# A change to a kernel

A Trainium2 kernel in raw Bass. Each change is traced through the code before it is run; then its result is given, and at the end why.

## The inputs

From the reference program:

~~~python
kernel_name = 'mk_xattn_seq_d2_seqx_r4_b05c26'
~~~

The reference program's inputs, by name, type and shape:

~~~text
x: float32 [16, 512, 256]
ctx_1024: float32 [16, 1601, 256]
mask_BxSxS2_ik1: int32 [16, 512, 1601]
mask_1xS2_bf0: bool [1, 1601]
L0_xattn_Wq: float32 [256, 256]
L0_xattn_bq: float32 [256]
L0_xattn_Wk: float32 [256, 256]
L0_xattn_bk: float32 [256]
L0_xattn_Wv: float32 [256, 256]
L0_xattn_bv: float32 [256]
L0_xattn_Wo: float32 [256, 256]
L0_xattn_bo: float32 [256]
L0_xattn_ln_g: float32 [256]
L0_xattn_ln_b: float32 [256]
L1_xattn_m_norm_w: float32 [256]
L1_xattn_in_proj_w: float32 [256, 1288]
L1_xattn_conv_w: float32 [768, 4]
L1_xattn_conv_b: float32 [768]
L1_xattn_dt_bias: float32 [8]
L1_xattn_A_log: float32 [8]
L1_xattn_D_skip: float32 [8]
L1_xattn_gnorm_w: float32 [512]
L1_xattn_out_proj_w: float32 [512, 256]
L1_xattn_ca_ln_w: float32 [256]
L1_xattn_ca_ln_b: float32 [256]
L1_xattn_Wq: float32 [256, 256]
L1_xattn_Wk: float32 [256, 256]
L1_xattn_Wv: float32 [256, 256]
L1_xattn_Wo: float32 [256, 256]
~~~

## The kernel

This version passes the check below. Parts that the changes do not touch are left out, as marked.

~~~python
from contextlib import ExitStack
import concourse.bass as bass
from concourse import mybir
F32 = mybir.dt.float32
BF16 = mybir.dt.bfloat16
F32R = mybir.dt.float32r
I32 = mybir.dt.int32
U8 = mybir.dt.uint8
ALU = mybir.AluOpType
ACT = mybir.ActivationFunctionType
AX = mybir.AxisListType
P = 128
H0, HD0 = 16, 16
H1, HD1 = 8, 32
GH = 4
G0, G1 = H0 // GH, H1 // GH
NG = G0 + G1
HM, PD, NS = 8, 64, 128
DI = HM * PD
TAPS = 4
MASKED = -(2.0 ** 100)
PADDED = -(2.0 ** 120)
EPS = 1e-5
NPART = 3
TERMS = ((0, 0), (0, 1), (1, 0), (1, 1), (0, 2), (2, 0))
KROWS = len(TERMS) * HD0
SROWS = KROWS + NPART
TERMS1 = ((0, 0), (1, 0), (0, 1))
NPART1 = 2
KROWS1 = len(TERMS1) * HD1
MROW1 = KROWS1 + NPART
SROWS1 = MROW1 + 1 + NPART1
ATANH = [1.0 / n for n in (17, 15, 13, 11, 9, 7, 5, 3)]
def xattn_mamba(nc, x, xt, ctxt, mask, maskt, mask1, wq0, bq0, wk0, bk0, wv0, bv0, wo0, bo0, ln_g, ln_b,
                norm_w, w_in, conv_w, conv_b, dt_bias, a_log, d_skip, gnorm_w, w_out, ca_w, ca_b,
                wq1, wk1, wv1, wo1, out):
    B, T, D = x.shape
    S = ctxt.shape[2]
    QT = T // P
    DT = D // P
    KT = -(-S // P)
    SP = KT * P
    LAST = S - (KT - 1) * P
    SE = S + S % 2
    NCHUNK = -(-SE // 512)
    CW = -(-SE // (2 * NCHUNK)) * 2
    CHUNKS = [(c, min(CW, SE - c)) for c in range(0, SE, CW)]
    KCH = [(c, min(CW, S - c)) for c in range(0, S, CW)]
    NC = len(CHUNKS)
    VW = HD0 + 1
    VROW = H0 * VW + 32 - VW
    PAIRED = [min(c, SE - CW) for c in range(0, SE, CW)]
    RAW = GH * QT * NC
    NENT = G0 * (RAW + 1) + NC + 1
    NCOUNT = G0 * (RAW + 1)
    UNITS = GH * QT * NC // 2
    NENT1 = G1 * UNITS + 1
    NPJ0 = DT + NC + NC + KT
    NPJ = 2 * NPJ0
    NPIECE = QT * NC + KT + 1
    NCH = 2 * DI // P // 2 + 2
    XT = DI // P
    DCONST = 16
    LEAD = 1
    NLOAD = 23
    NRELOAD = 3
    NCONST = 16
    NROWS = GH + 1 + 3 * G1 + G0 - 1
    SPN = 7 + len(ATANH) + 2
    CORDER = [XT, XT + 1] + list(range(XT))
    with ExitStack() as ctx:
        def sb(name, shape, dt):
            return ctx.enter_context(nc.sbuf_tensor(name, shape, dt))
        def sem(name):
            return ctx.enter_context(nc.semaphore(name))
# ... lines 76 to 99 left out
        after = sb("after", [P, P], F32)
# ... lines 101 to 119 left out
        mrow1 = [sb(f"mrow1_{g}", [NPART1 * 16, P], F32R) for g in range(G1)]
# ... lines 121 to 126 left out
        def at(name, shape, dt):
            n = 1
            for s in shape[1:]:
                n *= s
            off = place[0]
            place[0] += -(-n * (2 if dt is BF16 else 4) // 32) * 32
            return nc.alloc_sbuf_tensor_at(name, shape, dt, offset=off)
# ... lines 134 to 151 left out
        def at_offset(name, shape, dt, off):
            return nc.alloc_sbuf_tensor_at(name, shape, dt, offset=off)
        def by_head(ap):
            return ap.rearrange("p (h n) -> p h n", h=GH)
        KS = [at_offset("KS0", [P, GH, SP], BF16, k_first)]
        QS = [at_offset("QS0", [P, GH, T], BF16, q_first)]
        KS += [by_head(kst[:, i, :].bitcast(BF16)) for i in range(G0 - 1)]
        QS += [by_head(qst[:, i, :].bitcast(BF16)) for i in range(G0 - 1)]
        KS1 = [by_head(kst[:, 2 * g:2 * g + 2, :].rearrange("p a n -> p (a n)")) for g in range(G1)]
        QS1 = [by_head(qst[:, 2 * g:2 * g + 2, :].rearrange("p a n -> p (a n)")) for g in range(G1)]
        base = place[0]
        PR = at("PR", [P, 2, GH, T], F32)
# ... lines 164 to 181 left out
        GM = at("GM", [P, P], F32)
# ... lines 183 to 198 left out
        krows = nc.dram_tensor("const_krows", (3, GH * SP), BF16, kind="Internal").ap()
        krows1 = nc.dram_tensor("const_krows1", (3, GH * SP), F32, kind="Internal").ap()
        ps = ctx.enter_context(nc.psum_tensor("ps", [P, 8, 512], F32))
# ... lines 202 to 220 left out
        s_k1pad = sem("s_k1pad")
# ... lines 222 to 229 left out
        s_mrow1 = sem("s_mrow1")
        s_mload1 = [sem(f"s_mload1_{g}") for g in range(G1)]
# ... lines 232 to 240 left out
        s_pv = sem("s_pv")
# ... lines 242 to 249 left out
        s_xb = sem("s_xb")
# ... lines 251 to 254 left out
        s_rstd = sem("s_rstd")
# ... lines 256 to 308 left out
        s_xst1 = sem("s_xst1")
        s_xn1 = sem("s_xn1")
        s_fin = sem("s_fin")
        s_out = sem("s_out")
        def alone(eng):
            eng.nop(nofuse=True)
        PJ = []
        for layer in range(2):
            q = [(layer, "q", i) for i in range(DT)]
            k = [[(layer, "k", (i, c)) for c in range(NC)] for i in range(DT)]
            v = [(layer, "v", i) for i in range(KT)]
            if layer == 0:
                FRONT, BACK, V0 = q + k[0], k[1], v
                PJ += FRONT + BACK + V0
            else:
                SECOND, LASTQ = k[0] + v[:KT - 3] + k[1] + v[KT - 3:], q
                PJ += SECOND + LASTQ
        pj_index = {item: n for n, item in enumerate(PJ)}
        K1 = [item for item in SECOND if item[1] == "k"]
        rest_index = {item: n for n, item in enumerate(K1 + FRONT + BACK)}
        NREST, NREST0 = len(rest_index), len(FRONT + BACK)
        def rests(b, item):
            if item[0] == 0:
                return b * NREST + rest_index[item] - len(K1)
            return b * NREST + rest_index[item] + NREST0
        BACK_AT = (8, 13, 18, 23)
        pj_bank = {}
        for n, item in enumerate(FRONT):
            pj_bank[item] = 6 + n % 2
        for item in V0:
            pj_bank[item] = 7
        for n, item in enumerate(SECOND):
            pj_bank[item] = 6 + n % 2
        for n, item in enumerate(LASTQ):
            pj_bank[item] = n % 2
        ENTRIES = []
        for gi in range(G0):
# ... lines 346 to 359 left out
        SLOTS = 6
        FIRST1 = ENTRIES.index(("raw", 1, 0))
        CUTS = [(0, 61, 0, KT - 1)], [(61, FIRST1, 2, 4), (FIRST1, FIRST1 + 48, 5, KT - 1)], \
# ... lines 363 to 376 left out
        BACK_STEPS = {t: [ENTRIES[e][2] for slot in range(SLOTS) for e in beside[1].get((t, slot), ())
# ... lines 378 to 381 left out
        NSETS = 3
        assert len(ENTRIES1) == NENT1
        def raw1_place(k):
            h, i, c = k // (QT * NC // 2), k // (NC // 2) % QT, k % (NC // 2)
            return h, i, c, (PAIRED[2 * c], PAIRED[2 * c + 1])
        OUT_BANK = [0, 1, 3, 2]
        STACK = [2 * len(TERMS) * 16 + (16 if gi == 0 else 0) for gi in range(G0)]
        STACK1 = len(TERMS1) * 16
        NMX = 4
        PIECES = [(0, i, c, n) for i in range(QT) for c, n in KCH]
        PIECES += [(1, i, 0, T) for i in range(KT - 1)] + [(1, KT - 1, 0, T // 2), (1, KT - 1, T // 2, T // 2)]
        assert len(PIECES) == NPIECE and NPIECE % 2 == 0
        HALF = NPIECE // 2
        PIECE1, PIECE2, PIECE3 = 2, 10, 14
        def piece_dram(b, piece):
            kind, i, c, n = piece
            if kind == 0:
                return mask[b, i * P:(i + 1) * P, c:c + n], P, n
            rows = P if i < KT - 1 else LAST
            return maskt[b, i * P:i * P + rows, c:c + n], rows, n
        FRONT_EVERY = 7
        V_LN = (KT - 4) * 3 // 4 + 1
        V_IN = KT - 4 - V_LN
        block = ctx.enter_context(nc.Block())
        @block.sync
        def _(sp):
            nload = 0
            for dst, src in (
                (wq0_s[:, :, :], wq0.rearrange("(k p) n -> p k n", p=P)),
# ... lines 411 to 439 left out
            for j in range(GH):
                sp.dma_start(wo0_s[32 * j:32 * j + HD0, :, :],
                             wo0.rearrange("(g j d) n -> j d g n", j=GH, d=HD0)[j]).then_inc(s_w, 16)
            def load_pieces(b, bnext, lo, hi, first):
                for n in range(lo, hi):
                    src, rows, w = piece_dram(bnext, PIECES[n])
                    if not first or n >= 2:
                        sp.wait_ge(s_conv, n - 1 if first else (b + 1) * NPIECE + n - 1)
                        alone(sp)
                    sp.dma_start(stage[0:rows, n % 2, 0:w], src).then_inc(s_stage[n % 2], 16)
            def load_ctx(bnext):
                sp.dma_start(ctxs[:, :, :], ctxt[bnext].rearrange("(k p) n -> p k n", p=P)).then_inc(s_ctx, 16)
            def load_xt(bnext):
                sp.dma_start(xt_s, xt[bnext].rearrange("(k p) n -> p k n", p=P)).then_inc(s_xt, 16)
            def stack(b, gi):
                p0, blk = 64 * (gi % 2), gi // 2
                sp.wait_ge(s_slot, b * G0 + gi + 1)
                alone(sp)
                if gi == 0:
                    sp.dma_start(KS[0][KROWS:SROWS, :, :], krows.rearrange("r (h s) -> r h s", h=GH))\
                        .then_inc(s_stack[0], 16)
                for n, (kpart, qpart) in enumerate(TERMS):
                    sp.dma_start(KS[gi][HD0 * n:HD0 * (n + 1), :, 0:S], khl[p0:p0 + 64, kpart, 0:S])\
                        .then_inc(s_stack[gi], 16)
                for n, (kpart, qpart) in enumerate(TERMS):
                    sp.dma_start(QS[gi][HD0 * n:HD0 * (n + 1), :, :], qhl[p0:p0 + 64, blk, qpart, :])\
                        .then_inc(s_stack[gi], 16)
            def maxima_row(b, gi):
                sp.wait_ge(s_mrow, b * G0 + gi + 1)
                alone(sp)
                sp.dma_start(QS[gi][KROWS:SROWS, :, :], mrow[gi % 2][:, :]).then_inc(s_mload[gi], 16)
            def stack_k1(b, g):
                sp.wait_ge(s_restfree, rests(b, K1[NC * (g + 1) - 1]) + 1)
                alone(sp)
                for n, (kpart, qpart) in enumerate(TERMS1):
                    sp.dma_start(f(KS1[g][HD1 * n:HD1 * (n + 1), :, 0:S]), f(khl1[:, kpart, 0:S])).then_inc(s_k1[g], 16)
            def stack_q1(b, g):
                sp.wait_ge(s_q1, b * DT + g + 1)
                alone(sp)
                for n, (kpart, qpart) in enumerate(TERMS1):
                    sp.dma_start(f(QS1[g][HD1 * n:HD1 * (n + 1), :, :]), f(q1hl[:, g, qpart, :])).then_inc(s_qs1[g], 16)
            def maxima_row1(b, g):
                sp.wait_ge(s_mrow1, b * G1 + g + 1)
                alone(sp)
                for e in range(NPART1):
                    sp.dma_start(f(QS1[g][MROW1 + 1 + e:MROW1 + 2 + e, :, :]), f(mrow1[g][16 * e:16 * e + 16, :]))\
                        .then_inc(s_mload1[g], 16)
            for first in (*s_stack, *s_mload, *s_k1, *s_qs1, *s_mload1, s_out):
                sp.nop(nofuse=True).then_inc(first, LEAD)
            load_ctx(0)
            load_xt(0)
            sp.wait_ge(s_dconst, DCONST)
            for h in range(GH):
                sp.dma_start(krows1[:, h * SP:(h + 1) * SP], m1src[0:3, :]).then_inc(s_rows, 16)
            sp.dma_start(krows, maskk[0:3, :, :].rearrange("p k t -> p (k t)")).then_inc(s_rows, 16)
            sp.wait_ge(s_rows, 16 * (GH + 1))
            for g in range(G1):
                sp.dma_start(f(KS1[g][MROW1:SROWS1, :, :]), krows1.rearrange("r (h s) -> r h s", h=GH)).then_inc(s_rows, 16)
                sp.dma_start(f(KS1[g][KROWS1:MROW1, :, :]), krows1[1:2, :].broadcast_to([NPART, GH * SP])
                             .rearrange("r (h s) -> r h s", h=GH)).then_inc(s_rows, 16)
# ... lines 500 to 504 left out
            sp.wait_ge(s_rows, 16 * NROWS)
            sp.wait_ge(s_restfree, len(FRONT))
            for gi in range(2):
                stack(0, gi)
# ... lines 509 to 512 left out
            with sp.Fori(0, B) as b:
# ... lines 514 to 516 left out
                sp.dma_start(xres[:, :, :], x[b].rearrange("(i p) d -> p i d", p=P)).then_inc(s_x, 16)
                sp.wait_ge(s_pv, LEAD + b * NG * KT)
                alone(sp)
                stack(b, 3)
                maxima_row(b, 1)
                sp.wait_ge(s_pv, LEAD + b * NG * KT + KT)
                alone(sp)
                for dst, src in ((wk1_s, wk1), (win_s, w_in), (wq1_s, wq1)):
# ... lines 525 to 530 left out
                alone(sp)
                load_xt(bn)
                load_pieces(b, bn, 0, PIECE1, False)
                sp.wait_ge(s_vfree, (b + 1) * KT)
                alone(sp)
                load_ctx(bn)
                for g in range(G1):
                    stack_q1(b, g)
                load_pieces(b, bn, PIECE1, PIECE2, False)
                sp.wait_ge(s_restfree, rests(b + 1, FRONT[-1]) + 1)
                alone(sp)
                stack(b + 1, 0)
                load_pieces(b, bn, PIECE2, PIECE3, False)
                maxima_row1(b, 0)
                load_pieces(b, bn, PIECE3, QT * NC + 2, False)
                maxima_row1(b, 1)
                load_pieces(b, bn, QT * NC + 2, NPIECE, False)
                sp.wait_ge(s_pv, LEAD + b * NG * KT + G0 * KT + KT)
                alone(sp)
                stack(b + 1, 1)
                maxima_row(b + 1, 0)
                sp.wait_ge(s_restfree, rests(b + 1, BACK[-1]) + 1)
                alone(sp)
# ... lines 554 to 565 left out
        def _(pool):
# ... lines 567 to 589 left out
            def convert(n, count):
                kind, i, c, w = PIECES[n]
                rows = P if kind == 0 or i < KT - 1 else LAST
                dst = maskq[:, i, c:c + w] if kind == 0 else maskk[0:rows, i, c:c + w]
                pool.wait_ge(s_stage[n % 2], count)
                alone(pool)
                nc.gpsimd.tensor_scalar(dst, stage[0:rows, n % 2, 0:w], 0.0, MASKED, ALU.is_equal, ALU.mult)\
                    .then_inc(s_conv, 1)
            def pad_masks():
                nc.gpsimd.memset(maskq[:, :, S:SE], PADDED)
                nc.gpsimd.memset(maskk[:, KT - 1, :], PADDED).then_inc(s_vfix, 1)
            def parts(b, item):
                n = rests(b, item)
                pool.wait_ge(s_rest, n + 1)
                alone(pool)
                if item[0] == 1:
                    c, w = KCH[item[2][1]]
                    nc.gpsimd.tensor_tensor(khl1[:, 1, c:c + w], rest[:, 0:w], f(khl1[:, 0, c:c + w]), ALU.subtract)\
                        .then_inc(s_restfree, 1)
                    return
                if item[1] == "q":
                    (high, mid, low), r = (qhl[:, item[2], e, :] for e in range(NPART)), rest[:, :]
                else:
                    c, w = KCH[item[2][1]]
                    (high, mid, low), r = (khl[:, e, c:c + w] for e in range(NPART)), rest[:, 0:w]
                p = b * 2 * NREST0 + 2 * (rest_index[item] - len(K1))
                nc.gpsimd.tensor_tensor(r, r, high, ALU.subtract).then_inc(s_part, 1)
                pool.wait_ge(s_part, p + 1)
                alone(pool)
                nc.gpsimd.tensor_copy(mid, r).then_inc(s_part, 1)
                pool.wait_ge(s_part, p + 2)
                alone(pool)
                nc.gpsimd.tensor_tensor(low, r, mid, ALU.subtract).then_inc(s_restfree, 1)
            def zero_pads(i):
                nc.gpsimd.memset(KS[i][0:KROWS, :, S:SP], 0.0).then_inc(s_slot, 1)
            pool.wait_ge(s_dconst, DCONST)
            pool.wait_ge(s_rows, 16 * NROWS)
            pad_masks()
            pool.wait_ge(s_vfix, 1)
            for i in range(G0):
                zero_pads(i)
            for item in FRONT:
                parts(0, item)
            for n in range(NPIECE):
                convert(n, 16 * (n // 2 + 1))
            for item in BACK:
                parts(0, item)
            with pool.Fori(0, B) as b:
                pool.wait_ge(s_pv, LEAD + b * NG * KT)
                alone(pool)
                nc.gpsimd.memset(v0[:, :, 0:H0 * VW].rearrange("p k (h c) -> p k h c", c=VW)[:, :, :, HD0:VW], 1.0)
                nc.gpsimd.memset(v0[:, :, H0 * VW:VROW], 0.0).then_inc(s_vfix, 1)
                pool.wait_ge(s_x, 16 * (b + 1))
                for i in range(QT):
                    nc.gpsimd.tensor_tensor(xres[:, i, :], xres[:, i, :], bo_s[:, :], ALU.add).then_inc(s_xb, 1)
                for item in K1[:NC]:
                    parts(b, item)
                pool.wait_ge(s_mom, QT * (b + 1))
                alone(pool)
                nc.gpsimd.tensor_scalar(rstd[:, 0, :], moments[:, :, 1], EPS, 1.0, ALU.add, ALU.mult).then_inc(s_ve, 1)
                pool.wait_ge(s_ve, b + 1)
                nc.gpsimd.tensor_tensor(rstd[:, 0, :], rstd[:, 0, :], neghalf[:, :], ALU.pow).then_inc(s_rstd, 1)
                pool.wait_ge(s_pv, LEAD + b * NG * KT + G0 * KT)
                alone(pool)
                pool.wait_ge(s_rstd, b + 1)
                alone(pool)
                for g in range(G1):
                    nc.gpsimd.memset(f(QS1[g][KROWS1:MROW1, :, :]), 0.0).then_inc(s_k1pad, 1)
                    pool.wait_ge(s_k1pad, 2 * G1 * b + 2 * g + 1)
                    alone(pool)
                    nc.gpsimd.memset(f(KS1[g][0:KROWS1, :, S:SP]), 0.0).then_inc(s_k1pad, 1)
                    pool.wait_ge(s_k1pad, 2 * G1 * b + 2 * g + 2)
                    alone(pool)
                for i in range(2):
                    ins = nc.gpsimd.memset(rawc[:, i, 0:TAPS - 1], 0.0)
                ins.then_inc(s_pad, 1)
                pool.wait_ge(s_sq, QT * (b + 1))
                alone(pool)
                nc.gpsimd.tensor_scalar(rstd[:, 1, :], stats[:, :, 0], 1.0 / D, EPS, ALU.mult, ALU.add)\
# ... lines 669 to 672 left out
                def spread_a(c):
                    if c > 0:
                        pool.wait_ge(s_D, b * QT + c)
                        if c > 1:
                            pool.wait_ge(s_cum, b * (QT - 1) + c - 1)
                    nc.gpsimd.tensor_tensor(
                        aU[:, :, :], aa[:, c, :].unsqueeze(2).broadcast_to([P, HM, P]),
                        upto[:, :].unsqueeze(1).broadcast_to([P, HM, P]), ALU.mult).then_inc(s_au, 1)
# ... lines 681 to 725 left out
                pool.wait_ge(s_vfix, 1 + 2 * (b + 1))
                def piece(n):
                    convert(n, (b + 1) * 16 * HALF + 16 * (n // 2 + 1))
                for n in range(PIECE1):
                    piece(n)
                pool.wait_ge(s_q1hi, (b + 1) * DT)
                alone(pool)
                zero_pads(0)
                for item in FRONT:
                    parts(b + 1, item)
                for n in range(PIECE1, NPIECE):
                    piece(n)
                pool.wait_ge(s_pv, LEAD + b * NG * KT + G0 * KT + KT)
                alone(pool)
                for i in (1, 2):
                    zero_pads(i)
                for item in BACK:
                    parts(b + 1, item)
                pool.wait_ge(s_pv, LEAD + (b + 1) * NG * KT)
                alone(pool)
                zero_pads(3)
        @block.tensor
        def _(pe):
# ... lines 749 to 751 left out
            def project(b, item, bank, before):
                layer, kind, i = item
                if before is None:
                    pass
                elif before == (0, "v", before[2]):
                    pe.wait_ge(s_projfree, b * KT + before[2] + 1)
                elif before == (1, "v", before[2]):
                    pe.wait_ge(s_vfree, b * KT + before[2] + 1)
                else:
                    pe.wait_ge(s_rest, rests(b, before) + 1)
                for k in range(DT):
                    if kind == "q":
                        o = ps[:, bank, 0:T]
                        l = (wq0_s, wq1_s)[layer][:, k, i * P:(i + 1) * P]
                        r = (xt_s, xn)[layer][:, k, :]
                    elif kind == "k":
                        c, w = KCH[i[1]]
                        o = ps[:, bank, 0:w]
                        l = (wk0_s, wk1_s)[layer][:, k, i[0] * P:(i[0] + 1) * P]
                        r = ctxs[:, k, c:c + w]
                    else:
                        rows = P if i < KT - 1 else LAST
                        o = ps[0:rows, bank, 0:D]
                        l = ctxs[:, k, i * P:i * P + rows]
                        r = (wv0_s, wv1_s)[layer][:, k, :]
                    mm = pe.matmul(o, l, r, start=(k == 0), stop=(k == DT - 1))
                mm.then_inc(s_proj, 1)
            def left(b, e):
                while e >= 0 and ENTRIES[e][0] == "turn1" and isinstance(b, int):
                    e -= 1
                if e < 0:
                    pe.wait_ge(s_rawfree, LEAD + b * NCOUNT)
                elif ENTRIES[e][0] == "back":
                    pe.wait_ge(s_rest, rests(b, BACK[ENTRIES[e][2]]) + 1)
                elif ENTRIES[e][0] == "turn1":
                    pe.wait_ge(s_mrow1, b * G1)
                else:
                    pe.wait_ge(s_rawfree, LEAD + b * NCOUNT + counted[e] + 1)
            def entry(b, e):
# ... lines 791 to 799 left out
                if kind == "turn1":
                    pe.wait_ge(s_nm1, b * G1)
                    pe.transpose(ps[0:NPART1 * 16, bank, 0:P], f(nm1[:, :]), ident[:, :]).then_inc(s_t1, 1)
                    return
                if kind == "turn":
# ... lines 805 to 807 left out
                    return
                h, i, c = k // (QT * NC), k // NC % QT, k % NC
                c0, w = CHUNKS[c]
                pe.matmul(ps[:, bank, 0:w], QS[gi][0:KROWS, h, i * P:(i + 1) * P], KS[gi][0:KROWS, h, c0:c0 + w],
                          start=True, stop=True).then_inc(s_raw, 1)
            def entry1(b, n):
                kind, g, k = ENTRIES1[n]
                bank = 2 * (n % NSETS)
                if kind == "raw" and k == 0:
                    pe.wait_ge(s_k1[g], LEAD + (b + 1) * STACK1)
                    pe.wait_ge(s_k1pad, 2 * G1 * (b + 1))
                    pe.wait_ge(s_qs1[g], LEAD + (b + 1) * STACK1)
                if n >= NSETS:
                    pe.wait_ge(s_r1free, LEAD + b * NENT1 + n - NSETS + 1)
                if kind == "turn":
                    pe.wait_ge(s_nm1, b * G1 + g + 1)
                    pe.transpose(ps[0:NPART1 * 16, bank, 0:P], f(nm1[:, :]), ident[:, :]).then_inc(s_r1, 1)
                    return
                h, i, _, cc = raw1_place(k)
                for e in range(2):
                    mm = pe.matmul(ps[:, bank + e, 0:CW], QS1[g][0:MROW1 + 1, h, i * P:(i + 1) * P],
                                   KS1[g][0:MROW1 + 1, h, cc[e]:cc[e] + CW], start=True, stop=True)
                mm.then_inc(s_r1, 1)
            def scores(b, gi, t, between):
                for half in range(2):
                    n = (gi * KT + t) * 2 + half
                    if n >= 2:
                        pe.wait_ge(s_p, b * 2 * NG * KT + n - 1)
                    for e in range(2):
                        h = 2 * half + e
# ... lines 838 to 848 left out
            def times_v(b, gi, t, between):
                if t == 0:
                    if gi == G0:
                        pe.wait_ge(s_vfree, (b + 1) * KT)
                    else:
                        pe.wait_ge(s_ctxn, LEAD + b * NG + gi)
                    if gi > G0:
                        pe.wait_ge(s_scopy, b * G1 + gi - G0)
                if gi == 0:
                    pe.wait_ge(s_projfree, b * KT + t + 1)
                pe.wait_ge(s_p, b * 2 * NG * KT + (gi * KT + t + 1) * 2)
                for j in range(GH):
                    if gi < G0:
# ... lines 862 to 868 left out
                if gi >= G0:
                    between(t + 1, 4)
                    for j in range(GH):
                        mm = pe.matmul(ps[32 * j:32 * j + 32, 7, :], ones[:, 0:32], PR[:, t % 2, j, :],
                                       start=(t == 0), stop=(t == KT - 1), tile_position=(0, 32 * j))
                mm.then_inc(s_pv, 1)
                if gi < G0:
                    between(t + 1, 4)
                between(t + 1, 5)
            def sums(b, gi):
                if gi < G0:
                    pe.wait_ge(s_ctxn, LEAD + b * NG + gi + 1)
                    pe.wait_ge(s_projfree, (b + 1) * KT)
                    if gi > 0:
                        pe.wait_ge(s_norm, LEAD + b * NG + gi)
                    src, pk = ctxn[:, gi, :], pick0
                else:
# ... lines 886 to 890 left out
                mm.then_inc(s_sum, 1)
            def spread(b, gi, i):
                n = b * (G0 + 1) * QT + min(gi, G0) * QT
                if i == 0:
                    pe.wait_ge(s_rs, b * NG + gi + 1)
                else:
                    pe.wait_ge(s_spread, n + i)
                r = slice(32 * i, 32 * i + 32)
                pe.matmul(ps[:, 7, i * P:(i + 1) * P], sel[r, :], rsm[r, :], start=True, stop=True,
                          tile_position=(32 * i, 0)).then_inc(s_spread, 1)
            def group(b, gi):
                pos = gi - G0 if gi >= G0 else gi + G1
                be = b + 1 if gi >= G0 else b
                def between(t, slot):
                    if t == 1 and 0 < gi < G0 and slot < QT:
                        spread(b, gi - 1, slot)
                    for e in beside[pos].get((t, slot), ()):
                        entry(be, e)
# ... lines 909 to 912 left out
                else:
                    pe.wait_ge(s_mload1[gi - G0], LEAD + (b + 1) * 16 * NPART1)
                for t in range(KT + 1):
                    if t < KT:
# ... lines 917 to 926 left out
            def window_sums(b, c):
                pe.wait_ge(s_au, b * QT + c + 1)
                pe.wait_ge(s_dec, b + 1)
                if c > 1:
                    pe.wait_ge(s_Ecb, b * (QT - 1) + c - 1)
                elif c == 1:
                    pe.wait_ge(s_Ld, b * QT + 1)
                for e in range(2):
                    mm = pe.matmul(ps[:, 4 + e, :], after[:, :], aU[:, 4 * e:4 * e + 4, :], start=True, stop=True)
                mm.then_inc(s_D, 1)
            def whole_decays(b):
                pe.wait_ge(s_a, b + 1)
                pe.wait_ge(s_rawfree, LEAD + (b + 1) * NCOUNT)
                av = aa[:, :, :].rearrange("p c h -> p (c h)")
                pe.matmul(ps[:, 4, 0:QT * HM], after[:, :], av, start=True, stop=True)
                pe.matmul(ps[:, 4, QT * HM:2 * QT * HM], ones[:, :], av, start=True, stop=True).then_inc(s_dps, 1)
# ... lines 943 to 950 left out
            with pe.Fori(0, B) as b:
                pe.wait_ge(s_fin, LEAD + b * QT)
                pe.wait_ge(s_conv, (b + 1) * NPIECE)
                pe.wait_ge(s_vfix, 2 + 2 * b)
                for g in range(G0):
                    group(b, g)
                sums(b, G0 - 1)
                pe.wait_ge(s_wl, 16 * NRELOAD * (b + 1))
                second = list(SECOND)
                def fill(n):
                    for _ in range(n):
                        k = len(SECOND) - len(second)
                        item = second.pop(0)
                        project(b, item, pj_bank[item], SECOND[k - 2] if k >= 2 else None)
                def project_out(wo, lo, hi, n, gi=None):
                    for i in range(QT):
                        if gi is not None:
                            spread(b, gi, i)
                        for g in range(lo, hi):
                            mm = pe.matmul(ps[:, i, 0:D], ctxn[:, g, i * P:(i + 1) * P], wo[:, g, :],
                                           start=(g == 0), stop=(g == n - 1))
                        if hi == n:
                            mm.then_inc(s_o, 1)
                pe.wait_ge(s_p, (b * NG + G0) * KT * 2)
                project_out(wo0_s, 0, G0 - 1, G0, G0 - 1)
                fill(1)
                pe.wait_ge(s_norm, LEAD + b * NG + G0)
                project_out(wo0_s, G0 - 1, G0, G0)
                fill(1)
# ... lines 980 to 1060 left out
                def project_block(i):
                    for k in range(XT):
                        mm = pe.matmul(ps[:, OUT_BANK[i], 0:D], yt[:, k, i * P:(i + 1) * P], wout_s[:, k, :],
                                       start=(k == 0), stop=(k == XT - 1))
                    mm.then_inc(s_op, 1)
# ... lines 1066 to 1088 left out
                def forward():
                    n = len(FRONT) - len(front)
                    item = front.pop(0)
                    if n == 0:
                        pe.wait_ge(s_xt, 16 * (b + 2))
                        pe.wait_ge(s_ctx, 16 * (b + 2))
                        pe.wait_ge(s_vfree, (b + 1) * KT)
                    project(b + 1, item, pj_bank[item], FRONT[n - 2] if n >= 2 else None)
# ... lines 1097 to 1101 left out
                assert not front
                pe.wait_ge(s_rest, rests(b + 1, FRONT[-1]) + 1)
                pe.wait_ge(s_r1free, LEAD + (b + 1) * NENT1)
                for g in range(G1):
                    group(b, G0 + g)
                pe.wait_ge(s_norm, LEAD + b * NG + NG - 1)
                pe.wait_ge(s_p, (b + 1) * NG * KT * 2)
                sums(b, NG - 1)
                project_out(wo1_s, 0, G1 - 1, G1, NG - 1)
                pe.wait_ge(s_norm, LEAD + b * NG + NG)
                project_out(wo1_s, G1 - 1, G1, G1)
        @block.scalar
        def _(act):
# ... lines 1115 to 1117 left out
            def take(b, item, bank):
                layer, kind, i = item
                n = rests(b, item)
                if kind == "q":
                    for slot in (2 * i, 2 * i + 1):
                        act.wait_ge(s_stack[slot], LEAD + b * STACK[slot])
                    dst, src, r, bias = qhl[:, i, 0, :], ps[:, bank, 0:T], rest[:, 0:T], bq_c[:, i:i + 1]
                else:
                    c, w = KCH[i[1]]
                    src, r = ps[:, bank, 0:w], rest[:, 0:w]
                    if layer == 0:
                        for slot in range(2):
                            if i[0] == 0:
                                act.wait_ge(s_stack[2 + slot], LEAD + b * STACK[2 + slot])
                            else:
                                act.wait_ge(s_stack[slot], LEAD + (b + 1) * STACK[slot])
                        if i[0] == 0:
                            for g in range(G1):
                                act.wait_ge(s_k1[g], LEAD + b * STACK1)
                        dst, bias = khl[:, 0, c:c + w], bk_c[:, i[0]:i[0] + 1]
                    else:
                        if i[0] == 0:
                            for slot in range(2, G0):
                                act.wait_ge(s_stack[slot], LEAD + (b + 1) * STACK[slot])
                        else:
                            act.wait_ge(s_k1[0], LEAD + (b + 1) * STACK1)
                        dst, bias = khl1[:, 0, c:c + w], 0.0
                act.wait_ge(s_proj, b * NPJ + pj_index[item] + 1)
                nc.scalar.activation(dst, src, ACT.Identity, bias=bias)
                if not isinstance(n, int) or n > 0:
                    act.wait_ge(s_restfree, n)
                nc.scalar.activation(r, src, ACT.Identity, bias=bias).then_inc(s_rest, 1)
            def take_second(b, item):
                layer, kind, i = item
                if kind == "k":
                    take(b, item, pj_bank[item])
                    return
                act.wait_ge(s_proj, b * NPJ + pj_index[item] + 1)
                rows = P if i < KT - 1 else LAST
                nc.scalar.activation(v1[0:rows, i, :], ps[0:rows, pj_bank[item], 0:D], ACT.Copy).then_inc(s_vfree, 1)
            def take_q1(b, item):
                act.wait_ge(s_proj, b * NPJ + pj_index[item] + 1)
                nc.scalar.activation(q1hl[:, item[2], 0, :], ps[:, pj_bank[item], 0:T], ACT.Copy, scale=keep1_c)\
                    .then_inc(s_q1hi, 1)
            def window_decays(b, c):
                nb = b * QT + c
                act.wait_ge(s_D, nb + 1)
                act.wait_ge(s_yp, LEAD + nb)
                nc.scalar.activation(Ld[:, :, :].rearrange("p h t -> p (h t)"),
                                     ps[:, 4:6, :].rearrange("p a n -> p (a n)"), ACT.Exp).then_inc(s_Ld, 1)
            def exponentials(b, gi):
                scale = (HD0 if gi < G0 else HD1) ** -0.5
                for t in range(KT):
                    if gi == G0 + 1:
                        for j in BACK_STEPS[t]:
                            take(b + 1, BACK[j], 4 + ENTRIES.index(("back", 0, j)) % 2)
                    act.wait_ge(s_pv, LEAD + b * NG * KT + max(gi * KT + t - 1, 0))
                    for half in range(2):
                        act.wait_ge(s_s, b * 2 * NG * KT + (gi * KT + t) * 2 + half + 1)
                        nc.scalar.activation(PR[:, t % 2, 2 * half:2 * half + 2, :], ps[:, 2 * half:2 * half + 2, :],
                                             ACT.Exp, scale=scale).then_inc(s_p, 1)
                act.wait_ge(s_pv, LEAD + b * NG * KT + (gi + 1) * KT)
                g = gi if gi < G0 else gi - G0
                if gi >= G0:
                    act.wait_ge(s_norm, LEAD + b * NG + gi)
                    nc.scalar.activation(rs[:, :], ps[:, 7, :], ACT.Copy).then_inc(s_scopy, 1)
                nc.scalar.activation(ctxn[:, g, :], ps[:, 6, :], ACT.Copy).then_inc(s_ctxn, 1)
            act.nop(nofuse=True).then_inc(s_ctxn, LEAD)
            for item in FRONT:
                take(0, item, pj_bank[item])
            for j, item in enumerate(BACK):
                take(0, item, 4 + ENTRIES.index(("back", 0, j)) % 2)
            with act.Fori(0, B) as b:
# ... lines 1191 to 1193 left out
                def fill(n):
                    for _ in range(n):
                        take_second(b, second.pop(0))
# ... lines 1197 to 1200 left out
                def copy_raw(n):
                    bank = (3 + n) % 4
                    act.wait_ge(s_in, b * (1 + NCH + XT) + 2 + n)
                    if n < 2:
                        act.wait_ge(s_pad, b + 1)
                    else:
                        act.wait_ge(s_conv4, b * NCH + n - 1)
                    nc.scalar.activation(rawc[:, n % 2, TAPS - 1:TAPS - 1 + T], ps[:, bank, :], ACT.Copy)\
                        .then_inc(s_rawcp, 1)
# ... lines 1210 to 1236 left out
                def square(c):
                    act.wait_ge(s_g, b * QT + c + 1)
                    cs = slice(c * P, (c + 1) * P)
                    nc.scalar.activation(zs[:, :, cs], yt[:, :, cs], ACT.Square).then_inc(s_g2, 1)
# ... lines 1241 to 1258 left out
                act.wait_ge(s_xst1, b + 1)
                for k in range(DT):
                    nc.scalar.activation(xn[:, k, :], ps[:, 2 + k, :], ACT.Identity, bias=cab_c[:, k:k + 1],
                                         scale=caw_c[:, k:k + 1]).then_inc(s_xn1, 1)
                for item in LASTQ:
                    take_q1(b, item)
                for item in FRONT:
                    take(b + 1, item, pj_bank[item])
                for g in range(G1):
                    exponentials(b, G0 + g)
        @block.vector
        def _(dve):
            nconst = [0]
            def const(ins):
                ins.then_inc(s_dconst, 1)
                nconst[0] += 1
# ... lines 1275 to 1295 left out
            def take_v0(b, i):
                dve.wait_ge(s_proj, b * NPJ + pj_index[V0[i]] + 1)
                rows = P if i < KT - 1 else LAST
                nc.vector.tensor_tensor(
                    v0[0:rows, i, 0:H0 * VW].rearrange("p (h c) -> p h c", c=VW)[:, :, 0:HD0],
                    ps[0:rows, 7, 0:D].rearrange("p (h c) -> p h c", c=HD0),
                    bv_s[0:rows, :].rearrange("p (h c) -> p h c", c=HD0), ALU.add).then_inc(s_projfree, 1)
            def low_q1(b, item):
                i = item[2]
                dve.wait_ge(s_q1hi, b * DT + i + 1)
                nc.vector.scalar_tensor_tensor(out=q1hl[:, i, 1, :], in0=ps[:, pj_bank[item], 0:T], scalar=keep1_c,
                                               in1=f(q1hl[:, i, 0, :]), op0=ALU.mult, op1=ALU.subtract)\
                    .then_inc(s_q1, 1)
            def maxima(b, gi, e):
# ... lines 1310 to 1316 left out
                dve.wait_ge(s_mx, n * NMX + 1)
                nc.vector.tensor_scalar(part[0], mxr[:, :], -1.0, None, ALU.mult).then_inc(s_mx, 1)
                dve.wait_ge(s_mx, n * NMX + 2)
                nc.vector.scalar_tensor_tensor(out=mrest[:, :], in0=mxr[:, :], scalar=-1.0, in1=part[0], op0=ALU.mult,
# ... lines 1321 to 1325 left out
            def entry(b, e):
# ... lines 1327 to 1330 left out
                if kind == "turn1":
                    dve.wait_ge(s_t1, b)
                    dve.wait_ge(s_mload1[1], LEAD + (b - 1) * 16 * NPART1)
                    nc.vector.tensor_copy(mrow1[1][:, :], ps[0:NPART1 * 16, src_bank, 0:P]).then_inc(s_mrow1, 1)
                    return
                dve.wait_ge(s_raw, b * NCOUNT + counted[e] + 1)
# ... lines 1337 to 1351 left out
            def maxima1(b, g, n):
                m = b * G1 + g
                dve.wait_ge(s_r1free, LEAD + b * NENT1 + n + 1)
                nc.vector.tensor_reduce(mxr[:, :], mx[:, :, :].rearrange("p c n -> p n c"), AX.X, ALU.max)\
                    .then_inc(s_mx1, 1)
                dve.wait_ge(s_mx1, 2 * m + 1)
                nc.vector.tensor_scalar(nm1[:, 0:16], mxr[:, :], -1.0, None, ALU.mult).then_inc(s_mx1, 1)
                dve.wait_ge(s_mx1, 2 * m + 2)
                nc.vector.scalar_tensor_tensor(out=nm1[:, 16:32], in0=mxr[:, :], scalar=-1.0, in1=f(nm1[:, 0:16]),
                                               op0=ALU.mult, op1=ALU.subtract).then_inc(s_nm1, 1)
            def entry1(b, n):
# ... lines 1363 to 1365 left out
                if kind == "turn":
                    dve.wait_ge(s_mload1[g], LEAD + b * 16 * NPART1)
                    nc.vector.tensor_copy(mrow1[g][:, :], ps[0:NPART1 * 16, bank, 0:P]).then_inc(s_mrow1, 1)
                    dve.wait_ge(s_mrow1, b * G1 + g + 1)
                    nc.vector.memset(small[:, 1:2], 0.0).then_inc(s_r1free, 1)
                    return
# ... lines 1372 to 1376 left out
            def inverse(b, gi):
                n = b * NG + gi + 1
                dve.wait_ge(s_sum, b * (G0 + 1) + (gi + 1 if gi < G0 else G0 + 1))
                nc.vector.reciprocal(rsm[:, :], ps[:, 7, 0:P]).then_inc(s_rs, 1)
            def normalize(b, gi):
                n = b * NG + gi + 1
                g = gi if gi < G0 else gi - G0
                dve.wait_ge(s_spread, (b * (G0 + 1) + (gi + 1 if gi < G0 else G0 + 1)) * QT)
                dve.wait_ge(s_ctxn, LEAD + n)
                nc.vector.tensor_tensor(ctxn[:, g, :], ctxn[:, g, :], ps[:, 7, :], ALU.mult).then_inc(s_norm, 1)
            def divide(b, gi):
                n = b * NG + gi + 1
                dve.wait_ge(s_scopy, b * G1 + gi - G0 + 1)
                dve.wait_ge(s_ctxn, LEAD + n)
                dve.wait_ge(s_norm, LEAD + n - 1)
                nc.vector.reciprocal(rs[:, :], rs[:, :]).then_inc(s_rs, 1)
                dve.wait_ge(s_rs, n)
                g = gi - G0
                nc.vector.tensor_tensor(ctxn[:, g, :], ctxn[:, g, :], rs[:, :], ALU.mult).then_inc(s_norm, 1)
# ... lines 1396 to 1411 left out
            for first in (s_rawfree, s_r1free, s_norm, s_h, s_fin):
                dve.nop(nofuse=True).then_inc(first, LEAD)
            dve.wait_ge(s_conv, QT * NC)
            for e in ALONE0:
                entry(0, e)
            with dve.Fori(0, B) as b:
# ... lines 1418 to 1420 left out
                normalize(b, G0 - 1)
                dve.wait_ge(s_xb, QT * (b + 1))
                for i in range(QT):
                    n = b * QT + i + 1
# ... lines 1425 to 1430 left out
                    nc.vector.bn_aggr(moments[:, i, :], stats[:, i, :]).then_inc(s_mom, 1)
                dve.wait_ge(s_rstd, b + 1)
                dve.wait_ge(s_mom, QT * (b + 1))
                for i in range(QT):
# ... lines 1435 to 1450 left out
                def step(ins):
                    done[0] += 1
                    ins.then_inc(s_sp, 1)
                    dve.wait_ge(s_sp, b * SPN + done[0])
# ... lines 1455 to 1493 left out
                def gate_conv(n):
                    dve.wait_ge(s_th, b * NCH + n + 1)
                    nc.vector.scalar_tensor_tensor(out=xc[:, CORDER[n], :], in0=th[:, n % 2, :], scalar=1.0,
                                                   in1=xc[:, CORDER[n], :], op0=ALU.add, op1=ALU.mult)\
                        .then_inc(s_xc, 1)
# ... lines 1499 to 1561 left out
                for n in range(NENT1):
                    entry1(b, n)
                dve.wait_ge(s_conv, (b + 1) * NPIECE + QT * NC)
                for g in range(G1):
                    group(b, G0 + g)
# ... lines 1567 to 1571 left out
def _by_channel(a, head_width, np):
    n = a.shape[-1]
    a = a.reshape(a.shape[:-1] + (n // (GH * head_width), GH, head_width))
    return np.ascontiguousarray(np.swapaxes(a, -1, -2).reshape(a.shape[:-3] + (n,)))
def kernel(**inputs):
# ... lines 1577 to 1601 left out
    args = [nc.dram_tensor(f"in_{k}", a.shape, mybir.dt.from_np(a.dtype), kind="ExternalInput").ap()
            for k, a in laid.items()]
    out = nc.dram_tensor("out_0", x.shape, mybir.dt.from_np(x.dtype), kind="ExternalOutput").ap()
# ... lines 1605 to 1607 left out
~~~

## The check

Each version is built for the chip and then run in the instruction-level simulator with its race detector on. The run must end, and the outputs must be finite and agree with the reference within bounds. A version can fail by a data race, a semaphore race, a deadlock, NaN or inf, wrong values, a read of memory that it has not written, or a refusal by the build. The simulator fills memory that was never written with NaN and refuses most reads of bytes that still belong to an earlier tile.

## Change 1, to the kernel above

~~~diff
--- before.py
+++ after.py
@@ -312,6 +312,8 @@
         s_out = sem("s_out")
         def alone(eng):
             eng.nop(nofuse=True)
+        V_LN = (KT - 4) * 3 // 4 + 1
+        V_IN = KT - 4 - V_LN
         PJ = []
         for layer in range(2):
             q = [(layer, "q", i) for i in range(DT)]
@@ -321,7 +323,7 @@
                 FRONT, BACK, V0 = q + k[0], k[1], v
                 PJ += FRONT + BACK + V0
             else:
-                SECOND, LASTQ = k[0] + v[:KT - 3] + k[1] + v[KT - 3:], q
+                SECOND, LASTQ = v[:V_LN] + k[0] + v[V_LN:KT - 3] + k[1] + v[KT - 3:], q
                 PJ += SECOND + LASTQ
         pj_index = {item: n for n, item in enumerate(PJ)}
         K1 = [item for item in SECOND if item[1] == "k"]
@@ -392,7 +394,7 @@
         PIECES += [(1, i, 0, T) for i in range(KT - 1)] + [(1, KT - 1, 0, T // 2), (1, KT - 1, T // 2, T // 2)]
         assert len(PIECES) == NPIECE and NPIECE % 2 == 0
         HALF = NPIECE // 2
-        PIECE1, PIECE2, PIECE3 = 2, 10, 14
+        PIECE1, FRONT_PIECES, ROW1_STEP = 4, 2, 4
         def piece_dram(b, piece):
             kind, i, c, n = piece
             if kind == 0:
@@ -400,8 +402,6 @@
             rows = P if i < KT - 1 else LAST
             return maskt[b, i * P:i * P + rows, c:c + n], rows, n
         FRONT_EVERY = 7
-        V_LN = (KT - 4) * 3 // 4 + 1
-        V_IN = KT - 4 - V_LN
         block = ctx.enter_context(nc.Block())
         @block.sync
         def _(sp):
@@ -478,12 +478,6 @@
                 alone(sp)
                 for n, (kpart, qpart) in enumerate(TERMS1):
                     sp.dma_start(f(QS1[g][HD1 * n:HD1 * (n + 1), :, :]), f(q1hl[:, g, qpart, :])).then_inc(s_qs1[g], 16)
-            def maxima_row1(b, g):
-                sp.wait_ge(s_mrow1, b * G1 + g + 1)
-                alone(sp)
-                for e in range(NPART1):
-                    sp.dma_start(f(QS1[g][MROW1 + 1 + e:MROW1 + 2 + e, :, :]), f(mrow1[g][16 * e:16 * e + 16, :]))\
-                        .then_inc(s_mload1[g], 16)
             for first in (*s_stack, *s_mload, *s_k1, *s_qs1, *s_mload1, s_out):
                 sp.nop(nofuse=True).then_inc(first, LEAD)
             load_ctx(0)
@@ -536,15 +530,11 @@
                 load_ctx(bn)
                 for g in range(G1):
                     stack_q1(b, g)
-                load_pieces(b, bn, PIECE1, PIECE2, False)
+                load_pieces(b, bn, PIECE1, QT * NC, False)
                 sp.wait_ge(s_restfree, rests(b + 1, FRONT[-1]) + 1)
                 alone(sp)
                 stack(b + 1, 0)
-                load_pieces(b, bn, PIECE2, PIECE3, False)
-                maxima_row1(b, 0)
-                load_pieces(b, bn, PIECE3, QT * NC + 2, False)
-                maxima_row1(b, 1)
-                load_pieces(b, bn, QT * NC + 2, NPIECE, False)
+                load_pieces(b, bn, QT * NC, NPIECE, False)
                 sp.wait_ge(s_pv, LEAD + b * NG * KT + G0 * KT + KT)
                 alone(sp)
                 stack(b + 1, 1)
@@ -622,8 +612,18 @@
                 nc.gpsimd.tensor_tensor(low, r, mid, ALU.subtract).then_inc(s_restfree, 1)
             def zero_pads(i):
                 nc.gpsimd.memset(KS[i][0:KROWS, :, S:SP], 0.0).then_inc(s_slot, 1)
+            def clear_k1(b, g, heads):
+                n = 2 * G1 * (b + 1) + 2 * g
+                nc.gpsimd.memset(f(QS1[g][KROWS1:MROW1, 0:heads, :]), 0.0).then_inc(s_k1pad, 1)
+                pool.wait_ge(s_k1pad, n + 1)
+                alone(pool)
+                nc.gpsimd.memset(f(KS1[g][0:KROWS1, 0:heads, S:SP]), 0.0).then_inc(s_k1pad, 1)
+                pool.wait_ge(s_k1pad, n + 2)
+                alone(pool)
             pool.wait_ge(s_dconst, DCONST)
             pool.wait_ge(s_rows, 16 * NROWS)
+            for g in range(G1):
+                clear_k1(-1, g, GH)
             pad_masks()
             pool.wait_ge(s_vfix, 1)
             for i in range(G0):
@@ -642,24 +642,20 @@
                 pool.wait_ge(s_x, 16 * (b + 1))
                 for i in range(QT):
                     nc.gpsimd.tensor_tensor(xres[:, i, :], xres[:, i, :], bo_s[:, :], ALU.add).then_inc(s_xb, 1)
-                for item in K1[:NC]:
-                    parts(b, item)
+                pool.wait_ge(s_pv, LEAD + b * NG * KT + (G0 - 1) * KT)
+                pool.wait_ge(s_xb, QT * (b + 1))
+                alone(pool)
+                clear_k1(b, 0, GH)
+                pool.wait_ge(s_pv, LEAD + b * NG * KT + G0 * KT)
+                alone(pool)
+                clear_k1(b, 1, GH // 2)
                 pool.wait_ge(s_mom, QT * (b + 1))
                 alone(pool)
                 nc.gpsimd.tensor_scalar(rstd[:, 0, :], moments[:, :, 1], EPS, 1.0, ALU.add, ALU.mult).then_inc(s_ve, 1)
                 pool.wait_ge(s_ve, b + 1)
                 nc.gpsimd.tensor_tensor(rstd[:, 0, :], rstd[:, 0, :], neghalf[:, :], ALU.pow).then_inc(s_rstd, 1)
-                pool.wait_ge(s_pv, LEAD + b * NG * KT + G0 * KT)
-                alone(pool)
-                pool.wait_ge(s_rstd, b + 1)
-                alone(pool)
-                for g in range(G1):
-                    nc.gpsimd.memset(f(QS1[g][KROWS1:MROW1, :, :]), 0.0).then_inc(s_k1pad, 1)
-                    pool.wait_ge(s_k1pad, 2 * G1 * b + 2 * g + 1)
-                    alone(pool)
-                    nc.gpsimd.memset(f(KS1[g][0:KROWS1, :, S:SP]), 0.0).then_inc(s_k1pad, 1)
-                    pool.wait_ge(s_k1pad, 2 * G1 * b + 2 * g + 2)
-                    alone(pool)
+                for item in K1[:NC]:
+                    parts(b, item)
                 for i in range(2):
                     ins = nc.gpsimd.memset(rawc[:, i, 0:TAPS - 1], 0.0)
                 ins.then_inc(s_pad, 1)
@@ -731,9 +727,13 @@
                 pool.wait_ge(s_q1hi, (b + 1) * DT)
                 alone(pool)
                 zero_pads(0)
+                n = PIECE1
                 for item in FRONT:
                     parts(b + 1, item)
-                for n in range(PIECE1, NPIECE):
+                    for n in range(n, n + FRONT_PIECES):
+                        piece(n)
+                    n += 1
+                for n in range(n, NPIECE):
                     piece(n)
                 pool.wait_ge(s_pv, LEAD + b * NG * KT + G0 * KT + KT)
                 alone(pool)
@@ -815,7 +815,7 @@
                 bank = 2 * (n % NSETS)
                 if kind == "raw" and k == 0:
                     pe.wait_ge(s_k1[g], LEAD + (b + 1) * STACK1)
-                    pe.wait_ge(s_k1pad, 2 * G1 * (b + 1))
+                    pe.wait_ge(s_k1pad, 2 * G1 * (b + 2))
                     pe.wait_ge(s_qs1[g], LEAD + (b + 1) * STACK1)
                 if n >= NSETS:
                     pe.wait_ge(s_r1free, LEAD + b * NENT1 + n - NSETS + 1)
@@ -963,9 +963,10 @@
                         item = second.pop(0)
                         project(b, item, pj_bank[item], SECOND[k - 2] if k >= 2 else None)
                 def project_out(wo, lo, hi, n, gi=None):
+                    if gi is not None:
+                        for i in range(QT):
+                            spread(b, gi, i)
                     for i in range(QT):
-                        if gi is not None:
-                            spread(b, gi, i)
                         for g in range(lo, hi):
                             mm = pe.matmul(ps[:, i, 0:D], ctxn[:, g, i * P:(i + 1) * P], wo[:, g, :],
                                            start=(g == 0), stop=(g == n - 1))
@@ -1165,6 +1166,12 @@
                 act.wait_ge(s_yp, LEAD + nb)
                 nc.scalar.activation(Ld[:, :, :].rearrange("p h t -> p (h t)"),
                                      ps[:, 4:6, :].rearrange("p a n -> p (a n)"), ACT.Exp).then_inc(s_Ld, 1)
+            def maxima_row1(b, g):
+                act.wait_ge(s_mrow1, b * G1 + g + 1)
+                alone(act)
+                for e in range(NPART1):
+                    nc.scalar.dma_start(f(QS1[g][MROW1 + 1 + e:MROW1 + 2 + e, :, :]), f(mrow1[g][16 * e:16 * e + 16, :]))\
+                        .then_inc(s_mload1[g], 16)
             def exponentials(b, gi):
                 scale = (HD0 if gi < G0 else HD1) ** -0.5
                 for t in range(KT):
@@ -1176,6 +1183,8 @@
                         act.wait_ge(s_s, b * 2 * NG * KT + (gi * KT + t) * 2 + half + 1)
                         nc.scalar.activation(PR[:, t % 2, 2 * half:2 * half + 2, :], ps[:, 2 * half:2 * half + 2, :],
                                              ACT.Exp, scale=scale).then_inc(s_p, 1)
+                    if gi == G0 and t == ROW1_STEP:
+                        maxima_row1(b, 1)
                 act.wait_ge(s_pv, LEAD + b * NG * KT + (gi + 1) * KT)
                 g = gi if gi < G0 else gi - G0
                 if gi >= G0:
@@ -1262,8 +1271,9 @@
                                          scale=caw_c[:, k:k + 1]).then_inc(s_xn1, 1)
                 for item in LASTQ:
                     take_q1(b, item)
-                for item in FRONT:
+                for n, item in enumerate(FRONT):
                     take(b + 1, item, pj_bank[item])
+                maxima_row1(b, 0)
                 for g in range(G1):
                     exponentials(b, G0 + g)
         @block.vector
~~~

### Trace

1. The diff, in order.
 - `V_LN`/`V_IN` are defined earlier. `SECOND` becomes `v[:V_LN] + k[0] + v[V_LN:KT-3] + k[1] + v[KT-3:]` (banks 6/7, `s_proj`, `s_rest`, `s_vfree`).
 - `PIECE1` goes 2 to 4; `FRONT_PIECES` = 2, `ROW1_STEP` = 4.
 - SP loses `maxima_row1` and regroups its `load_pieces` calls.
 - Pool gains `clear_k1` (`QS1`, `KS1`, `s_k1pad`), run once before the loop. In the loop clears come earlier and `parts` of `K1[:NC]` later. Pieces are interleaved with FRONT.
 - PE waits for `2 * G1 * (b + 2)`; `project_out` issues all spreads first.
 - ACT gains `maxima_row1` as DMAs, for row 0 after the FRONT takes and for row 1 inside group G0.

2. `SECOND` order. `K1` filters "k" items, so it is still k[0], then k[1]; `rest_index` is unchanged. V items still rise, so `s_vfree >= b*KT + i + 1` names the right increment. The length is unchanged, and k[1] starts at V_LN + NC + KT-3-V_LN = NC+KT-3, its old index. Only k[0] and `v[:V_LN]` change places. Banks are `6 + n % 2` by position, and both `fill` routines take `pj_bank[item]`. `project` waits on `SECOND[k-2]` by kind. Order and banks agree.

3. Does the first item, now a v, miss a wait that a k take held? ACT writes `v1` after `s_proj` of this batch. PE finishes matmuls in program order as the Trainium skill's TensorE page states, so group 5 of the previous batch has read `v1`. Bank 6 at the first fill: `sums` waited `s_ctxn >= LEAD + b*NG + G0`. Bank 7 at the second: `s_norm` was waited. Closed.

4. `s_k1pad`, G1 = 2. Before the loop b = -1 gives n = 0 and 2: waits 1,2,3,4. Loop b = 0 gives n = 4 and 6: waits 5..8. PE for b = 0 waits 8; for b = 1, 12. The counts match, and one engine makes all the increments.

5. Is half of the heads enough for g = 1? `KS1[1]` is `kst[:, 2:4, :]`; bf16 `KS[3]` is `kst[:, 2, :]`, as G0-1 = 3 slots are used. One slot holds GH*SP bf16, or two heads of fp32. Heads 0,1 overlap `KS[3]`; heads 2,3 lie in slot 3, which no `KS` uses. Rows 99 to 101 of slot 3 hold `krows1` loaded once before the loop, and nothing overlays it. The same overlap of slots and heads holds for `QS1`. The first clear covers all GH heads.

6. Does the earlier clear hit live data? `clear_k1(b, 0, GH)` waits `s_pv >= LEAD + b*NG*KT + 3*KT`: groups 0 to 2 are complete. `KS1[0]`/`QS1[0]` are `KS[1]`, `KS[2]`, `QS[1]`, `QS[2]`, last used by group 2. `clear_k1(b, 1, ...)` waits for group 3. The stack DMAs write columns 0:S of `KS1` and rows 0:96 of `QS1`, disjoint from pads and rows 96:99. The initial clear waits `s_rows`, and the first stack waits `s_slot`, incremented after it on Pool behind completion waits. No overlap remains.

7. Pool now waits `s_mom` before `parts` of k[0]. Can that form a cycle? `s_mom` needs `s_xb` (earlier on Pool) and `s_o`. PE reaches `s_o` after one fill, a v with `before` None. So `s_mom` arrives. ACT can take the first k item, whose `s_restfree` count is from the previous BACK; the second needs Pool past `s_rstd`, which depends on no k. Next, `s_pad` and the second rstd stand behind k[0]'s parts, which need the first V_LN+NC fills on PE and ACT. How many fills precede the transposes is in left-out lines; the name `V_LN` fits that amount but does not prove it. No cycle is shown by the printed lines.

8. Pieces. With four `BACK_AT` values NC is taken as 4, and QT = 4 makes QT*NC = 16. FRONT has six items. Pool: pieces 0..3, then item 0 with 4,5, and so on; `n` after the inner loop is 5, then 6. After item 5 the pieces 14,15 are done; the rest start at 16, none skipped. SP loads up to 15, needing conversion 13, which comes after FRONT item 4 (12,13). Then SP waits for the last FRONT `s_restfree`, which Pool reaches without load 16. Load 16 needs conversion 14. No cycle.

9. SP now blocks on conversions 0,1 before `load_ctx(bn)`. PE needs `s_ctx` in `forward`. FRONT follows LASTQ in `PJ`, and LASTQ follows the mamba output. Pool reaches piece 0 after its mamba work, with `s_vfix` 1+2(b+1); no printed wait there needs the new ctx. Closed as far as printed.

10. ACT DMA operands: destination one partition by 2048 fp32, source [16,128] of `mrow1[g]`, both SBUF, plain fp32 copy; the Trainium skill's DMA page lets ACT issue such copies through HWDGE. Row 0 waits `s_mrow1 >= 2b+1`, row 1 `2b+2`; the DVE copy is the increment. Rows 100,101 are rewritten only after PE's transposes, which follow the previous batch's groups. `s_mload1[g]` gets LEAD from SP, and DVE passes `>= 1` before the DMA can exist; later waits are for LEAD+32(b+1), the full total of both DMAs. No semaphore ambiguity.

11. Row 1 deadlock? ACT stops after step 4 of group G0 until `turn1` is done on PE and DVE. PE can issue scores for 5 and finish `times_v` for 4 meanwhile. `turn1` must be in the entries spread beside those steps; its place is left out. `left` handles skipping back past `turn1` to e < 0, which suggests an early place. DVE's own wait for 16 conversions is met by Pool after FRONT without ACT. Row 0 precedes group G0's `s_mload1[0]` wait on PE; `entry1` needs only SP, DVE and Pool, and ACT has already given the FRONT takes. No cycle is seen.

12. `project_out`: spreads all write bank 7, each waiting for the former `s_spread`; the output matmuls use banks 0..3 and come after the `s_p` wait. `normalize` waits for all QT spreads. Closed.

13. Forecast: no printed line breaks. The riskiest new access is ACT's row 1 DMA wait at step 4, ordered by `s_mrow1 >= b * G1 + 2` and consumed at `s_mload1[1]`; the remaining risk is a deadlock from unseen `turn1` or fill positions. A pass is the likelier result.

Verdict before the run: it passes the check (chance of passing: 80 in 100).

### Result

The version passed the check. It also gave the right result on a Trainium2 chip.

## Why change 1 passed

A near version failed with a data race:

~~~text
RaceCondition: Serialization hazard (Pool instruction with Q7 core 6 writing SBUF partitions 96-111 then Pool instruction with Q7 core 0 writing SBUF partitions 96-111): the earlier instruction is Pool instruction #97 and engine Pool is only synchronized with Pool instructions through #93 when the current instruction issues; two Q7 cores both reading, or both writing, the same 16 SBUF partitions at the same time can corrupt data and hang the Pool engine (seen on trn2 hardware). Make the Pool engine wait for the earlier instruction's completion before it issues the current one.
Earlier instruction:
[cut]
~~~

From that version to this one:

~~~diff
--- before.py
+++ after.py
@@ -644,4 +644,5 @@
                     nc.gpsimd.tensor_tensor(xres[:, i, :], xres[:, i, :], bo_s[:, :], ALU.add).then_inc(s_xb, 1)
                 pool.wait_ge(s_pv, LEAD + b * NG * KT + (G0 - 1) * KT)
+                pool.wait_ge(s_xb, QT * (b + 1))
                 alone(pool)
                 clear_k1(b, 0, GH)
~~~

The riskiest new access is the first memset of `clear_k1(b, 0, GH)`. Its destination `QS1[g][KROWS1:MROW1, ...]` starts at partition 96 (`KROWS1` = 3 * 32), so Q7 core 0 writes it. The Pool adds just before it write `xres[:, i, :]` from partition 0, where core 6 owns partitions 96 to 111. The wait on `s_pv` counts PE work and says nothing about those adds.

`pool.wait_ge(s_xb, QT * (b + 1))` closes this: each add increments `s_xb`, so the memset issues only after all of them have completed.

The near version lacks only that line. Its message names core 6, then core 0, both writing partitions 96-111. It says that Pool was synchronized only through #93 when the current instruction issued, with #97 still open. Instruction #97 is likely the last add and the current one likely the `QS1` memset, since the operands are cut from the message.

In the earlier kernel the clears came after the waits on `s_mom` and `s_rstd`. DVE waits for `s_xb` ahead of the work that increments `s_mom`, so the adds were done.

The deciding rule is in the message: two Q7 cores must not write the same 16 partitions at once. The Trainium skill's GPSIMD page adds that consecutive Pool instructions are no barrier between cores. Inside `clear_k1`, the waits on `s_k1pad` separate the start-96 and start-0 memsets.

The trace in hindsight. The forecast was right, but the riskiest place was never tested. Step 6 checked the early clear only for overlap of data with other engines and ended "No overlap remains"; it did not consider which Q7 core writes partitions 96 to 98, nor name the new `s_xb` wait. Step 9 is false in "FRONT follows LASTQ in `PJ`": `PJ` begins with `FRONT` and ends with `LASTQ`; only the next batch's FRONT comes after LASTQ in execution. Steps 7, 9 and 11 rested partly on left-out lines, and step 11 guessed an early place for `turn1`. The passing run and the right result on the chip settle those deadlock doubts for the tested shape.

To carry over. When a Pool instruction whose operand starts at a partition other than 0 is moved behind other Pool work, compare which Q7 core touches each 16 partitions and find a wait or an explicit drain that shows that work complete. A wait on another engine's progress does not serve unless that progress itself lies behind a wait for the Pool work.
